# A change to a kernel

A Trainium2 kernel in Tile. Each change is traced through the code before it is run; then its result is given, and at the end why.

## The inputs

The reference program's inputs, by name, type and shape:

~~~text
L0_attn_x: float32 [1, 2048, 512]
L0_attn_w_qkv: float32 [512, 1536]
L0_attn_w_out: float32 [512, 512]
L0_attn_q_gain: float32 [16]
L0_ffn_gate_w: float32 [512, 8]
L0_ffn_w_gate: float32 [8, 512, 352]
L0_ffn_w_up: float32 [8, 512, 352]
L0_ffn_w_down: float32 [8, 352, 512]
L0_ffn_sw_gate: float32 [512, 704]
L0_ffn_sw_up: float32 [512, 704]
L0_ffn_sw_down: float32 [704, 512]
~~~

## The kernel

This version passes the check below. Parts that the changes do not touch are left out, as marked.

~~~python
from contextlib import ExitStack
import numpy as np
import concourse.bass as bass
import concourse.tile as tile
from concourse import mybir
from concourse.masks import make_causal_mask, make_identity
from concourse._compat import with_exitstack
F32 = mybir.dt.float32
AF = mybir.ActivationFunctionType
ALU = mybir.AluOpType
AX = mybir.AxisListType
PSUM = bass.MemoryType.PSUM
P = 128
S = 2048
DM = 512
NH = 16
HD = 32
NC = DM // P
QB = 512
NB = S // QB
NT = S // P
TPB = QB // P
NE = 8
HE = 352
EPS_QK = 1e-6
EPS_LN = 1e-5
MASKED = -1e30
GAIN_MAX = 40.0
def rope_table():
    half = HD // 2
    inv_freq = np.float32(10000.0) ** (-np.arange(half, dtype=np.float32) / np.float32(half))
    theta = np.arange(S, dtype=np.float32)[:, None] * inv_freq[None, :]
    return np.concatenate([np.cos(theta), np.sin(theta)], axis=1).astype(np.float32)
# ... lines 34 to 36 left out
):
    nc = tc.nc
    with (
        tc.tile_pool(name="fconst", bufs=1) as fc,
        tc.tile_pool(name="f1", bufs=1) as f1,
        tc.tile_pool(name="f2", bufs=2) as f2,
        tc.tile_pool(name="f3", bufs=3) as f3,
        tc.tile_pool(name="fps_s", bufs=2, space=PSUM) as ps_s,
        tc.tile_pool(name="fps_av", bufs=1, space=PSUM) as ps_av,
        tc.tile_pool(name="fps_m", bufs=3, space=PSUM) as ps_m,
    ):
        ones = fc.tile([P, 32], F32, name="ones")
        nc.gpsimd.memset(ones, 1.0)
        KV, Q, PR = 7, 4, 3
        taken = [0]
        def carve(n, c):
            taken[0] += n
            return mem[:, taken[0] - n : taken[0]].rearrange("p (c m) -> p c m", c=c)
# ... lines 55 to 63 left out
        def psum(name):
            if scores_idle[0]:
                lone[0] += 1
                if lone[0] % 7 in (3, 5):
                    lone[1] = ps_s.tile([P, 2, QB], F32, tag="s", name=name)
                    return lone[1][:, 0, :]
                if lone[0] % 7 in (4, 6):
                    return lone[1][:, 1, :]
            return ps_m.tile([P, QB], F32, tag="m", name=name)
        due = {}
        now = [0]
        def later(k, what):
            due.setdefault(now[0] + k, []).append(what)
        def x_transposed(t):
            def step():
                pst = psum(f"fps_xT{t}")
                for c in range(NC):
                    nc.tensor.transpose(pst[:, c * P : (c + 1) * P], xs[t][:, c * P : (c + 1) * P], ident)
                nc.scalar.copy(xT[:, t, :], pst)
            return [step]
# ... lines 84 to 87 left out
            def part(cs):
                if not ps:
                    ps.append(psum(f"fps_qkv{u}_{tl}")[:, 0 : 3 * P].rearrange("p (s m) -> p s m", s=3))
                for c in cs:
                    nc.tensor.matmul(
                        ps[0],
                        xT[:, t, c * P : (c + 1) * P],
                        wq_sb[c].rearrange("p (s m) -> p s m", s=3)[:, :, g * P : (g + 1) * P],
                        start=(c == 0),
                        stop=(c == NC - 1),
                    )
            def first():
                part((0, 1))
            def second():
                part((2, 3))
                nc.scalar.copy(qk_at[u % 2][:, tl, :].rearrange("p (s m) -> p s m", s=2), ps[0][:, 0:2, :])
                nc.scalar.copy(v_at[u % KV][:, tl, :], ps[0][:, 2, :])
                if tl == TPB - 1:
                    norm_rope(u)
            return [first, second]
        def norm_rope(u):
# ... lines 109 to 112 left out
            rn = small.tile([P, 2 * NH], F32, tag="rn", name=f"frn{u}")
# ... lines 114 to 122 left out
            def squares():
                nc.scalar.activation(sq, flat, AF.Square)
            def lengths():
                nc.vector.tensor_reduce(rn, sq.rearrange("p (h d) -> p h d", d=HD), AX.X, ALU.add)
            seed = []
            def roots():
                seed.append(inv_sqrt_seed(nc, small, rn, EPS_QK, f"frn{u}"))
            def scale():
                inv_sqrt_step(nc, small, rn, rn, EPS_QK, seed[0], f"frn{u}")
                gains4 = gain[:, 4 * g : 4 * g + 4].unsqueeze(1).to_broadcast([P, TPB, 4])
                nc.vector.tensor_tensor(rn4[:, :, 0, :], rn4[:, :, 0, :], gains4, ALU.mult)
                nc.vector.tensor_tensor(heads, heads, rn.unsqueeze(2).to_broadcast([P, 2 * NH, HD]), ALU.mult)
# ... lines 135 to 158 left out
        EARLY = 2
        def qk_transposed(u, s):
            def step():
                psr = psum(f"fps_qkT{u}_{s}")
                for tl in range(TPB):
                    nc.tensor.transpose(
                        psr[:, tl * P : (tl + 1) * P], qk_at[u % 2][:, tl, s * P : (s + 1) * P], ident
                    )
                dst = q_at[u % Q] if s == 0 else k_at[u % KV].rearrange("p t m -> p (t m)")
                if s == 0:
                    nc.vector.tensor_copy(dst, psr)
                else:
                    nc.scalar.copy(dst, psr)
                ready.add((u, s))
            return step
        res = {}
        def fetch(t):
            res[t] = f3.tile([P, DM], F32, tag="res", name=f"fres{t}")
            nc.sync.dma_start(res[t], x[0, t * P : (t + 1) * P, :])
        def project(t):
            ps = []
            def part(gs):
                if not ps:
                    ps.append(psum(f"fps_o{t}"))
                for g in gs:
                    nc.tensor.matmul(
                        ps[0], xs[t][:, g * P : (g + 1) * P], wo_sb[:, g, :], start=(g == 0), stop=(g == NC - 1)
                    )
            def first():
                part((0, 1))
            def second():
# ... lines 190 to 192 left out
                stats = small.tile([P, 6], F32, tag="ln_stats", name=f"fstats{t}")
                nc.vector.bn_stats(stats, r)
                mv = small.tile([P, 2], F32, tag="ln_mv", name=f"fmv{t}")
                nc.vector.bn_aggr(mv, stats)
                seed = []
                def normed():
                    rstd = small.tile([P, 1], F32, tag="ln_rstd", name=f"frstd{t}")
                    inv_sqrt_step(nc, small, rstd, mv[:, 1:2], EPS_LN, seed[0], f"fln{t}")
                    nc.vector.tensor_scalar(xs[t], r, mv[:, 0:1], rstd, ALU.subtract, ALU.mult)
                    nc.sync.dma_start(x1d[t * P : (t + 1) * P, :], xs[t])
                    shorts.append((now[0] + 1, gate_transposed(t), None))
                    if t + 2 < NT:
                        fetch(t + 2)
# ... lines 206 to 208 left out
        def gate_transposed(t):
            def step():
                psx = psum(f"fps_x1T{t}")
                for c in range(NC):
                    nc.tensor.transpose(psx[:, c * P : (c + 1) * P], xs[t][:, c * P : (c + 1) * P], ident)
                x1T = x1T_at[t]
                nc.scalar.copy(x1T, psx)
                x1T_done(t, x1T)
                shorts.insert(0, (now[0] + 1, gate(t, x1T), None))
            return step
        def gate(t, x1T):
            def step():
                pg = psum(f"fps_gate{t}")
                for c in range(NC):
                    nc.tensor.matmul(
                        pg[:, 0:NE], x1T[:, c * P : (c + 1) * P], gw[:, c, :], start=(c == 0), stop=(c == NC - 1)
                    )
                nc.vector.tensor_copy(logits[:, t, :], pg[:, 0:NE])
            return step
        units = [(g, b, kt) for g in range(NC) for b in range(NB) for kt in range(TPB * (b + 1))]
        NU = len(units)
# ... lines 230 to 233 left out
        def offset(n):
            g, b, kt = units[n]
            return max(0, kt * P - b * QB)
        pss = {}
        def scores(n):
# ... lines 239 to 241 left out
            pss[n] = [ps_s.tile([P, 2, QB], F32, tag="s", name=f"fps_s{n}_{j}") for j in range(2)]
# ... lines 243 to 251 left out
        def exps(n, j):
            off = offset(n)
            nc.scalar.activation(
                pr_at[n % PR][:, 2 * j : 2 * j + 2, off:], pss[n][j][:, :, off:], AF.Exp, bias=neg_gmax
            )
            if j == 1:
                del pss[n]
        def causal(n):
            g, b, kt = units[n]
            if kt >= b * TPB:
                off = offset(n)
                d = pr_at[n % PR][:, :, off : off + P]
                nc.gpsimd.affine_select(d, d, [[0, 4], [1, P]], ALU.is_ge, 0.0, base=0, channel_multiplier=-1)
        def sums(n):
# ... lines 266 to 270 left out
            if kt == 1:
                accs[g, b] = (
                    f2.tile([P, 3, QB], F32, tag="acc3", name=f"facc3_{g}_{b}"),
                    f2.tile([P, 1, QB], F32, tag="acc1", name=f"facc1_{g}_{b}"),
# ... lines 275 to 282 left out
        def values(n):
# ... lines 284 to 286 left out
            if kt == 0:
                avs[g, b] = ps_av.tile([P, QB], F32, tag="av", name=f"fps_av{g}_{b}")
# ... lines 289 to 296 left out
            if kt == TPB * b + TPB - 1:
                y = f2.tile([P, QB], F32, tag="y", name=f"fy{g}_{b}")
                nc.scalar.copy(y, avs.pop((g, b)))
                shorts.insert(0, (now[0] + 1, normalize(g, b, y), None))
        def normalize(g, b, y):
            def step():
                pm = psum(f"fps_sum{g}_{b}")
                for i in range(4):
                    acc = accs[g, b][i // 3]
                    nc.tensor.matmul(pm[32 * i : 32 * i + 32, :], ones, acc[:, i % 3, :], start=True, stop=True)
                del accs[g, b]
                rec = f1.tile([P, QB], F32, tag="rec", name=f"frec{g}_{b}")
                nc.scalar.activation(rec, pm, AF.Ln)
                nc.scalar.activation(rec, rec, AF.Exp, scale=-1.0)
                later(1, lambda: divide(rec, pm))
            def divide(rec, pm):
                nc.vector.tensor_tensor(pm, pm, rec, ALU.mult)
                nc.vector.scalar_tensor_tensor(rec, pm, -2.0, rec, ALU.add, ALU.mult)
                by_tile = lambda a: a.rearrange("p (t m) -> p t m", t=TPB)
                nc.vector.scalar_tensor_tensor(
                    xa[:, b * TPB : (b + 1) * TPB, g * P : (g + 1) * P], by_tile(y), -1.0, by_tile(rec), ALU.mult, ALU.mult
                )
                if g == NC - 1:
                    if b == 0:
                        fetch(0)
                        fetch(1)
                    queue.extend((None, project(b * TPB + tl)) for tl in range(TPB))
# ... lines 324 to 329 left out
        def may_start(u, n):
            if u is None:
                return True
            old = u - KV
            return (u < 2 or (u - 2, 1) in ready) and (old < 0 or n - 2 > last_of[old // NB * NB + NB - 1])
        def long_step(n):
            if not running:
                if not queue or not may_start(queue[0][0], n):
                    return False
                running.extend(queue.pop(0)[1])
            running.pop(0)()
            if not running and not read and (not queue or queue[0][0] is None):
                read.append(n)
                x_is_read()
            return True
        def short_step(n):
            for i, (at, step, u) in enumerate(shorts):
                if at <= n and (u is None or u < Q or n > last_of[u - Q]):
                    del shorts[i]
                    step()
                    return True
            return False
        with tc.manual_schedule():
            tiles = [(u, tl) for u in range(NB) for tl in range(TPB)]
            def tile_step(i):
                if i + 2 < NT:
                    x_transposed(i + 2)[0]()
                for step in qkv(*tiles[i]):
                    step()
# ... lines 359 to 372 left out
            while n < NU + 2 or queue or running or shorts or due:
# ... lines 374 to 387 left out
                if n < NT - EARLY * TPB:
                    tile_step(n + EARLY * TPB)
                else:
                    long_step(n)
                if 0 <= n - 2 < NU:
# ... lines 393 to 399 left out
EW = 2 * NC * HE + 3 * DM
NTILES = (2 * S + NE * (P - 1)) // P
I32 = mybir.dt.int32
def load_expert(nc, dst, g_src, u_src, d_src):
    n = NC * HE
    full = HE // P
    nc.sync.dma_start(dst[:, 0:n].rearrange("p (c h) -> p c h", c=NC), g_src.rearrange("(c p) h -> p c h", p=P))
    nc.sync.dma_start(dst[:, n : 2 * n].rearrange("p (c h) -> p c h", c=NC), u_src.rearrange("(c p) h -> p c h", p=P))
    d = dst[:, 2 * n :].rearrange("p (c m) -> p c m", c=3)
    nc.sync.dma_start(d[:, 0:full, :], d_src[0 : full * P, :].rearrange("(c p) m -> p c m", p=P))
    nc.sync.dma_start(d[0 : HE - full * P, full, :], d_src[full * P : HE, :])
def inv_sqrt(nc, pool, dst, src, eps, name):
    n = src.shape[-1]
    y = pool.tile([P, n], F32, tag=f"is_y{n}", name=f"{name}_y")
    w = pool.tile([P, n], F32, tag=f"is_w{n}", name=f"{name}_w")
    nc.vector.tensor_scalar(src, src, eps, None, ALU.add)
    nc.vector.tensor_scalar(y.bitcast(I32), src.bitcast(I32), -0.5, float(0x5F3759DF), ALU.mult, ALU.add)
    for i in range(3):
        nc.vector.tensor_tensor(w, src, y, ALU.mult)
        nc.vector.scalar_tensor_tensor(w, w, -0.5, y, ALU.mult, ALU.mult)
        nc.vector.scalar_tensor_tensor(dst if i == 2 else y, w, 1.5, y, ALU.add, ALU.mult)
def inv_sqrt_seed(nc, pool, src, eps, name):
    n = src.shape[-1]
    y = pool.tile([P, n], F32, tag=f"is_y{n}", name=f"{name}_y")
    nc.scalar.activation(y, src, AF.Ln, bias=eps)
    nc.scalar.activation(y, y, AF.Exp, scale=-0.5)
    return y
def inv_sqrt_step(nc, pool, dst, src, eps, y, name):
    n = src.shape[-1]
    w = pool.tile([P, n], F32, tag=f"is_w{n}", name=f"{name}_w")
    nc.vector.scalar_tensor_tensor(w, src, eps, y, ALU.add, ALU.mult)
    nc.vector.scalar_tensor_tensor(w, w, -0.5, y, ALU.mult, ALU.mult)
    nc.vector.scalar_tensor_tensor(dst, w, 1.5, y, ALU.add, ALU.mult)
def shared_parts(shared):
    full = 2 * HE // P * P
    cut = lambda lo, n, c: shared[:, lo : lo + n].rearrange("p (c h) -> p c h", c=c)
    n = NC * full
    return cut(0, n, NC), cut(n, n, NC), cut(2 * n, NC * P, NC), cut(2 * n + NC * P, (full // P + 1) * DM, full // P + 1)
def load_shared_expert(nc, shared, sw_gate, sw_up, sw_down):
    wg, wu, wm, wd = shared_parts(shared)
    full = 2 * HE // P * P
    half = P // 2
    by_chunk = lambda a: a.rearrange("(c p) h -> p c h", p=P)
    nc.sync.dma_start(wg, by_chunk(sw_gate[:, 0:full]))
    nc.sync.dma_start(wu, by_chunk(sw_up[:, 0:full]))
    nc.sync.dma_start(wm[:, :, 0:half], by_chunk(sw_gate[:, full:]))
    nc.sync.dma_start(wm[:, :, half:], by_chunk(sw_up[:, full:]))
    nc.sync.dma_start(wd[:, 0 : full // P, :], by_chunk(sw_down[0:full, :]))
    nc.sync.dma_start(wd[half:, full // P, :], sw_down[full:, :])
def gate_logits(tc, xs, gw, logits, ident, x1T_place, x1T_done):
    nc = tc.nc
    with tc.tile_pool(name="ps_gl", bufs=2, space=PSUM) as ps_gl:
        for t in range(NT):
            pst = ps_gl.tile([P, DM], F32, tag="x", name=f"ps_glT{t}")
            for c in range(NC):
                nc.tensor.transpose(pst[:, c * P : (c + 1) * P], xs[t][:, c * P : (c + 1) * P], ident)
            x1T = x1T_place(t)
            nc.scalar.copy(x1T, pst)
            x1T_done(t, x1T)
            pg = ps_gl.tile([P, NE], F32, tag="g", name=f"ps_gl{t}")
# ... lines 460 to 462 left out
def sparse_moe(tc, big, shared, xs, ident, logits, w_gate, w_up, w_down, x1d, x1Td, x1T_kept, idxd, yd, accd, out):
    nc = tc.nc
    NHC = (HE + P - 1) // P
    widths = [min(P, HE - c * P) for c in range(NHC)]
    with (
        tc.tile_pool(name="mconst", bufs=1) as mc,
        tc.tile_pool(name="m1", bufs=1) as m1,
        tc.tile_pool(name="m2", bufs=2) as m2,
        tc.tile_pool(name="m4", bufs=4) as m4,
        tc.tile_pool(name="m5", bufs=5) as m5,
        tc.tile_pool(name="ps_x", bufs=1, space=PSUM) as ps_x,
        tc.tile_pool(name="ps_gu", bufs=2, space=PSUM) as ps_gu,
        tc.tile_pool(name="ps_h", bufs=1, space=PSUM) as ps_h,
        tc.tile_pool(name="ps_d", bufs=2, space=PSUM) as ps_d,
    ):
        ones = mc.tile([P, P], F32, name="mones")
        nc.gpsimd.memset(ones, 1.0)
        lent_early = big[:, 5 * EW + NT // 2 * DM : 6 * EW]
        before = lent_early[:, 0:P]
        nc.gpsimd.affine_select(before, ones, [[1, P]], ALU.is_gt, 0.0, base=0, channel_multiplier=-1)
        rank = lent_early[:, P : 2 * P].rearrange("p (t e) -> p t e", t=NT)
        for e in range(NE):
            nc.gpsimd.memset(rank[:, :, e : e + 1], float(NE - e))
        table = mc.tile([P, NTILES], I32, name="table")
        nc.gpsimd.iota(table, [[P, NTILES]], base=0, channel_multiplier=0)
        tile_starts = mc.tile([P, NTILES], F32, name="tile_starts")
        nc.vector.tensor_copy(tile_starts, table)
        number = mc.tile([P, NT], I32, name="number")
        nc.gpsimd.iota(number, [[P, NT]], base=0, channel_multiplier=1)
        rows_of = mc.tile([P, NTILES], I32, name="rows_of")
        taken = [(NE - 1) * EW]
        def lent(n):
            taken[0] += n
            return big[:, taken[0] - n : taken[0]]
        CH = 6
        BT = 2
        W = BT * P
        def hidden(a):
            return a.rearrange("p (c m) -> p c m", c=CH)
        hid_lent = [hidden(lent(CH * W)) for _ in range(2)]
        spare = m1.tile([P, CH * W], F32, name="spare")
        def layer_norm(dst, src, name):
            stats = m2.tile([P, 6], F32, tag="ln_stats", name=f"stats{name}")
            nc.vector.bn_stats(stats, src)
            mv = m2.tile([P, 2], F32, tag="ln_mv", name=f"mv{name}")
            nc.vector.bn_aggr(mv, stats)
            rstd = m2.tile([P, 1], F32, tag="ln_rstd", name=f"rstd{name}")
            inv_sqrt(nc, m2, rstd, mv[:, 1:2], EPS_LN, f"ln{name}")
            nc.vector.tensor_scalar(dst, src, mv[:, 0:1], rstd, ALU.subtract, ALU.mult)
        def by_expert(name):
            return lent(NT * NE).rearrange("p (t e) -> p t e", t=NT)
        sc = by_expert("sc")
        def wide(a):
            return a.unsqueeze(2).to_broadcast([P, NT, NE])
        def reduced(src, op, name):
            r = mc.tile([P, NT], F32, name=name)
            nc.vector.tensor_reduce(r, src, AX.X, op)
            return r
        nc.vector.tensor_tensor(sc, logits, wide(reduced(logits, ALU.max, "lmax")), ALU.subtract)
        nc.scalar.activation(sc, sc, AF.Exp)
        rsum = mc.tile([P, NT], F32, name="rsum")
        nc.vector.reciprocal(rsum, reduced(sc, ALU.add, "lsum"))
        nc.vector.tensor_tensor(sc, sc, wide(rsum), ALU.mult)
        hots, tops = [], []
# ... lines 527 to 543 left out
        pc = ps_h.tile([P, 2, NE * NT], F32, tag="h", name="ps_count")
        def count():
            nc.tensor.matmul(pc[:, 0, :], before, flat, start=True, stop=True)
            nc.tensor.matmul(pc[:, 1, :], ones, flat, start=True, stop=True)
        slot_i = mc.tile([P, 2, NT], I32, name="slot_i")
        upto_flat = lent(NE * NT)
        slot_f, of_tile_f = (lent(2 * NT).rearrange("p (k t) -> p k t", k=2) for _ in range(2))
        def place():
            tot = sc.rearrange("p t e -> p (t e)")
            nc.vector.tensor_copy(tot, pc[:, 1, :])
            upto = upto_flat.rearrange("p (e t) -> p e t", e=NE)
            nc.vector.tensor_tensor_scan(
                upto_flat, chain.rearrange("p e t -> p (e t)"), tot, 0.0, ALU.mult, ALU.add
            )
            up_i = m1.tile([P, NE], I32, name="up_i")
            nc.vector.tensor_scalar(up_i, upto[:, :, NT - 1], float(P - 1), None, ALU.add)
            pos = upto
            nc.vector.tensor_tensor(upto_flat, pc[:, 0, :], upto_flat, ALU.add)
            nc.vector.tensor_tensor(upto_flat, upto_flat, tot, ALU.subtract)
            whole_i = m1.tile([P, NE], I32, name="whole_i")
            nc.vector.tensor_scalar(whole_i, up_i, 7, 7, ALU.arith_shift_right, ALU.logical_shift_left)
            whole = m1.tile([P, NE], F32, name="whole")
            nc.vector.tensor_copy(whole, whole_i)
            ends = m1.tile([P, NE], F32, name="ends")
            nc.vector.tensor_tensor_scan(ends, ones[:, 0:NE], whole, 0.0, ALU.mult, ALU.add)
            first = m1.tile([P, NE], F32, name="first_slot")
            nc.vector.tensor_tensor(first, ends, whole, ALU.subtract)
            nc.vector.tensor_tensor(pos, pos, first.unsqueeze(2).to_broadcast([P, NE, NT]), ALU.add)
            slot = slot_f
            for k in range(2):
                mine = chain
                nc.vector.tensor_tensor(mine, pos, by_e[k], ALU.mult)
                nc.vector.tensor_reduce(slot[:, k, :], mine.rearrange("p e t -> p t e"), AX.X, ALU.add)
            nc.vector.tensor_copy(slot_i, slot)
            of_tile = m1.tile([P, 2, NT], I32, name="of_tile")
            nc.vector.tensor_scalar(of_tile, slot_i, 7, None, ALU.arith_shift_right)
            nc.vector.tensor_copy(of_tile_f, of_tile)
            nc.vector.tensor_scalar(slot, slot, float(NTILES), None, ALU.mult)
            nc.vector.scalar_tensor_tensor(slot, of_tile_f, float(1 - P * NTILES), slot, ALU.mult, ALU.add)
            at = m1.tile([P, 2, NT], I32, name="slot_at")
            nc.vector.tensor_copy(at, slot)
            past = m5.tile([P, DM], F32, tag="row", name="past")[:, 0 : NTILES * (NE - 1)]
            past = past.rearrange("p (i e) -> p i e", i=NTILES)
            nc.vector.tensor_tensor(
                past,
                ends[:, 0 : NE - 1].unsqueeze(1).to_broadcast([P, NTILES, NE - 1]),
                tile_starts.unsqueeze(2).to_broadcast([P, NTILES, NE - 1]),
                ALU.is_le,
            )
            expert = tile_starts
            nc.vector.tensor_reduce(expert, past, AX.X, ALU.add)
            nc.vector.tensor_scalar(table, expert, float(EW), None, ALU.mult)
            stores = []
            for t in range(NT):
                for k in range(2):
                    store = nc.gpsimd.indirect_dma_start(
                        idxd,
                        bass.IndirectOffsetOnAxis(ap=at[:, k, t : t + 1], axis=0),
                        number[:, t : t + 1],
                        None,
                    )
                    for other in stores:
                        tc.declare_no_dep(store.ins, other.ins, reason="no two tokens have the same slot")
                    stores.append(store)
            nc.gpsimd.dma_start(rows_of, idxd.rearrange("(p i) o -> p (i o)", i=NTILES))
        def load_routed(e):
            load_expert(nc, big[:, e * EW : (e + 1) * EW], w_gate[e], w_up[e], w_down[e])
        HALF = NT // 2
        NBL = NT // BT
        wg, wu, wm, wd = shared_parts(shared)
        hids, held = {}, {}
        def block_of_x(b):
            if b < NBL // 2:
                a = x1T_kept[:, b * BT * DM : (b + 1) * BT * DM]
            else:
                n = b - NBL // 2
                a = spare[:, 0 : BT * DM] if n == 0 else big[:, (n - 1) * BT * DM : n * BT * DM]
            return a
        def read_block(b):
            n = b - NBL // 2
            nc.sync.dma_start(block_of_x(b), x1Td[:, n * BT * DM : (n + 1) * BT * DM])
        def hid_of(b):
            if b == NBL // 2 - 1:
                return hidden(spare[:, :])
            if b < NBL // 2:
                return hid_lent[b % 2]
            return hidden(big[:, (3 * BT * DM + b % 2 * CH * W) :][:, 0 : CH * W])
        def shared_up(b, j):
            x = block_of_x(b).rearrange("p (t c m) -> p t c m", t=BT, c=NC)
            hid = hid_of(b)
            name = f"s{b}_{j}"
            def product(tag, w, lo):
                ps = ps_gu.tile([P, W], F32, tag=tag, name=f"ps_{tag}{name}")
                for c in range(NC):
                    nc.tensor.matmul(
                        ps.rearrange("p (t m) -> p t m", t=BT),
                        w[:, c, lo : lo + P],
                        x[:, :, c, :],
                        start=(c == 0),
                        stop=(c == NC - 1),
                    )
                return ps
            if j < CH - 1:
                pg = product("g", wg, j * P)
                act = m2.tile([P, HE], F32, tag="h", name=f"act{name}")[:, 0:W]
                nc.scalar.activation(act, pg, AF.Silu)
                pu = product("u", wu, j * P)
                nc.vector.tensor_tensor(hid[:, j, :], pu, act, ALU.mult)
            else:
                half = P // 2
                pm = product("u", wm, 0)
                act = m2.tile([P, HE], F32, tag="h", name=f"act{name}")[:, 0:W]
                nc.scalar.activation(act[half:, :], pm[:half, :], AF.Silu)
                nc.vector.tensor_tensor(hid[half:, j, :], pm[half:, :], act[half:, :], ALU.mult)
        def shared_down(b, done):
            hid = hid_of(b)
            for tl in range(BT):
                t = b * BT + tl
                pd = ps_d.tile([P, DM], F32, tag="d", name=f"ps_ds{t}")
                for j in range(CH):
                    lo = 0 if j < CH - 1 else P // 2
                    nc.tensor.matmul(
                        pd,
                        hid[lo:, j, tl * P : (tl + 1) * P],
                        wd[lo:, j, :],
                        start=(j == 0),
                        stop=(j == CH - 1),
                    )
                done(t, pd)
        DIRECT = 2 * BT
        def row_of(t):
            if t < DIRECT:
                held[t] = xs[t]
            else:
                held[t] = m5.tile([P, DM], F32, tag="row", name=f"x1_{t}")
                nc.sync.dma_start(held[t], x1d[t * P : (t + 1) * P, :])
        def first_done(t, pd):
            x1 = held.pop(t)
            acc = m5.tile([P, DM], F32, tag="row", name=f"acc{t}") if t < DIRECT else x1
            nc.vector.tensor_tensor(acc, pd, x1, ALU.add)
            nc.sync.dma_start(accd[t * P : (t + 1) * P, :], acc)
        class Tile:
            pass
        def fetch(i):
            if i < NTILES:
                r = m5.tile([P, DM], F32, tag="row", name=f"rows{i}")
                nc.gpsimd.indirect_dma_start(
                    r, None, x1d, bass.IndirectOffsetOnAxis(ap=rows_of[:, i : i + 1], axis=0)
                )
                fetched[i] = r
        fetched = {}
        def transposed(i):
            src = fetched.pop(i)
            pst = ps_x.tile([P, NC, P], F32, tag="x", name=f"ps_xT{i}")
            for c in range(NC):
                nc.tensor.transpose(pst[:, c, :], src[:, c * P : (c + 1) * P], ident)
            xT = m2.tile([P, NC, P], F32, tag="xT", name=f"xT{i}")
            nc.any.tensor_copy(xT, pst)
            return xT
        def hidden_transposed(i, h):
            ph = ps_h.tile([P, NHC, P], F32, tag="h", name=f"ps_hT{i}")
            for c, w in enumerate(widths):
                nc.tensor.transpose(ph[:w, c, :], h[:, c * P : c * P + w], ident)
            hT = m2.tile([P, NHC, P], F32, tag="hT", name=f"hT{i}")
            nc.any.tensor_copy(hT[:, 0 : NHC - 1, :], ph[:, 0 : NHC - 1, :])
            nc.any.tensor_copy(hT[: widths[-1], NHC - 1, :], ph[: widths[-1], NHC - 1, :])
            return hT
        def down(i, hT, at_e):
            pd = ps_d.tile([P, DM], F32, tag="d", name=f"ps_dr{i}")
            for c, w in enumerate(widths):
                nc.tensor.matmul(
                    pd,
                    hT[:w, c, :],
                    big[:w, bass.ds(at_e + (2 * NC * HE + c * DM), DM)],
                    start=(c == 0),
                    stop=(c == NHC - 1),
                )
            y = m4.tile([P, DM], F32, tag="y", name=f"y{i}")
            nc.any.tensor_copy(y, pd)
            nc.sync.dma_start(yd[i * P : (i + 1) * P, :], y)
        def with_experts(t, acc):
            for k in range(2):
                y = m4.tile([P, DM], F32, tag="y", name=f"y{k}_{t}")
                nc.gpsimd.indirect_dma_start(
                    y, None, yd, bass.IndirectOffsetOnAxis(ap=slot_i[:, k, t : t + 1], axis=0)
                )
                nc.vector.scalar_tensor_tensor(acc, y, tops[k][:, t : t + 1], acc, ALU.mult, ALU.add)
        def finish(t, acc):
            layer_norm(acc, acc, t)
            nc.sync.dma_start(out[0, t * P : (t + 1) * P, :], acc)
        def read_rows(b):
            for t in range(b * BT, (b + 1) * BT):
                row_of(t)
            for t in range(b * BT - HALF, (b + 1) * BT - HALF):
                held[t] = m5.tile([P, DM], F32, tag="row", name=f"old{t}")
                nc.sync.dma_start(held[t], accd[t * P : (t + 1) * P, :])
        def early_rows(t):
            with_experts(t, held[t])
        def old_rows(t):
            acc = held.pop(t)
            with_experts(t, acc)
            finish(t, acc)
        def second_done(t, pd):
            acc = held.pop(t)
            nc.vector.tensor_tensor(acc, pd, acc, ALU.add)
            finish(t, acc)
        with tc.manual_schedule(engines={mybir.EngineType.PE, mybir.EngineType.SP}):
            loads = {(0, 0): 0, (0, 3): 1, (1, 0): 2, (1, 3): 3, (2, 0): 4, (2, 3): 6, (3, 1): 7, (3, 5): 5}
            for b in range(NBL // 2):
                for j in range(CH):
                    shared_up(b, j)
                    if j == 0:
                        if b > 0:
# ... lines 757 to 764 left out
            for i in range(3):
                fetch(i)
            xT = transposed(0)
            shared_down(NBL // 2 - 1, first_done)
            read_block(NBL // 2)
            prev = None
            for i in range(NTILES):
                fetch(i + 3)
                at_e = nc.tensor.value_load(table[0:1, i : i + 1], min_val=0, max_val=(NE - 1) * EW)
                gu = []
                for kind, at in (("g", 0), ("u", NC * HE)):
                    ps = ps_gu.tile([P, HE], F32, tag=kind, name=f"ps_{kind}r{i}")
                    for c in range(NC):
                        nc.tensor.matmul(
                            ps,
                            xT[:, c, :],
                            big[:, bass.ds(at_e + (at + c * HE), HE)],
                            start=(c == 0),
                            stop=(c == NC - 1),
                        )
                    if kind == "g":
                        h = m2.tile([P, HE], F32, tag="h", name=f"h{i}")
                        nc.scalar.activation(h, ps, AF.Silu)
                        if prev is not None:
                            hT = hidden_transposed(prev[0], prev[1])
                        if i + 1 < NTILES:
                            next_xT = transposed(i + 1)
                    else:
                        nc.vector.tensor_tensor(h, ps, h, ALU.mult)
                if prev is not None:
                    down(prev[0], hT, prev[2])
                prev = (i, h, at_e)
                xT = next_xT
            work = {}
            for b in range(NBL // 2, NBL):
                first = b * BT
                work[b] = [lambda t=first + k: early_rows(t) for k in range(BT)]
                work[b] += [lambda t=first - HALF + k: old_rows(t) for k in range(BT)]
            for b in range(NBL // 2, NBL):
                for j in range(CH):
                    shared_up(b, j)
                    if j == 0:
                        if b == NBL // 2:
                            hT = hidden_transposed(prev[0], prev[1])
                            down(prev[0], hT, prev[2])
                        else:
                            shared_down(b - 1, second_done)
                        read_rows(b)
                        if b + 1 < NBL:
                            read_block(b + 1)
                    elif work[b]:
                        work[b].pop(0)()
            shared_down(NBL - 1, second_done)
def general_attention(tc, mem, more, x1d, xs, wq_sb, wo_sb, gain, rope_sb, ident, pow_mh, layer_norm, small):
    nc = tc.nc
    with (
        tc.tile_pool(name="aconst2", bufs=1) as ac,
        tc.tile_pool(name="pp", bufs=6) as pp,
        tc.tile_pool(name="ps_s", bufs=5, space=PSUM) as ps_s,
        tc.tile_pool(name="ps_av", bufs=1, space=PSUM) as ps_av,
        tc.tile_pool(name="ps_m", bufs=2, space=PSUM) as ps_m,
    ):
        mask = ac.tile([P, P], F32, name="mask")
# ... lines 828 to 831 left out
        ] for i in range(2))
        def turn(at, n, t, w):
            return more[:, at + t % n * w : at + (t % n + 1) * w]
        sq_at = mem[:, 2 * NB * NC * QB : 2 * NB * NC * QB + 2 * DM]
        qks, qTs = {}, {}
        def qkv(t):
            b, tl = divmod(t, TPB)
            pst = ps_m.tile([P, QB], F32, tag="m", name=f"ps_xT{t}")
            for c in range(NC):
                nc.tensor.transpose(pst[:, c * P : (c + 1) * P], xs[t][:, c * P : (c + 1) * P], ident)
            xT = turn(0, 2, t, DM).rearrange("p (c m) -> p c m", c=NC)
            nc.vector.tensor_copy(xT.rearrange("p c m -> p (c m)"), pst)
            qk = turn(2 * DM, 2, t, 2 * DM)
            for s in range(3):
                psq = ps_m.tile([P, QB], F32, tag="m", name=f"ps_qkv{t}_{s}")
                for c in range(NC):
                    nc.tensor.matmul(
                        psq,
                        xT[:, c, :],
                        wq_sb[c][:, s * DM : (s + 1) * DM],
                        start=(c == 0),
                        stop=(c == NC - 1),
                    )
                dst = qk[:, s * DM : (s + 1) * DM] if s < 2 else vn[b][:, tl, :]
                nc.scalar.copy(dst, psq)
            sq = sq_at
            nc.gpsimd.tensor_tensor(sq, qk, qk, ALU.mult)
            rn = small.tile([P, 2 * NH], F32, tag="rn", name=f"rn{t}")
            nc.vector.tensor_reduce(rn, sq.rearrange("p (h d) -> p h d", d=HD), AX.X, ALU.add)
            nc.gpsimd.tensor_scalar(rn, rn, EPS_QK, None, ALU.add)
            nc.gpsimd.tensor_tensor(rn, rn, pow_mh, ALU.pow)
            nc.gpsimd.tensor_tensor(rn[:, 0:NH], rn[:, 0:NH], gain, ALU.mult)
# ... lines 864 to 880 left out
        def qk_transposed(t):
            b, tl = divmod(t, TPB)
            qk = qks.pop(t)
            qTs[t] = turn(6 * DM, 3, t, DM).rearrange("p (c m) -> p c m", c=NC)
            for s, dst in ((0, qTs[t]), (1, kT[b][:, :, tl * P : (tl + 1) * P])):
                psr = ps_m.tile([P, NC, P], F32, tag="m", name=f"ps_qkT{t}_{s}")
                for g in range(NC):
                    at = s * DM + g * P
                    nc.tensor.transpose(psr[:, g, :], qk[:, at : at + P], ident)
                nc.vector.tensor_copy(dst, psr)
        sums, yT, avs = {}, {}, {}
        def probabilities(t, g, i):
            b, tl = divmod(t, TPB)
            r = slice(32 * i, 32 * i + 32)
            if i == 0:
                sums[t, g] = small.tile([P, 4, NB], F32, tag="sums", name=f"sums{t}_{g}")
            mx = small.tile([P, NB], F32, tag="mx", name=f"mx{t}_{g}_{i}")
            st = []
            for j in range(b + 1):
                w = QB if j < b else (tl + 1) * P
                ps = ps_s.tile([P, QB], F32, tag="s", name=f"ps_s{t}_{g}_{i}_{j}")
# ... lines 902 to 911 left out
            if b > 0:
                nm = small.tile([P, 1], F32, tag="nm", name=f"nm{t}_{g}_{i}")
# ... lines 914 to 916 left out
            for j, (ps, w) in enumerate(st):
                e = pp.tile([P, QB], F32, tag="p", name=f"p{t}_{g}_{i}_{j}")
# ... lines 919 to 923 left out
        def values(t, g, i, pr):
            b, tl = divmod(t, TPB)
            h = 4 * g + i
            if i == 0:
                avs[t, g] = ps_av.tile([P, P], F32, tag="av", name=f"ps_av{t}_{g}")
            av = avs[t, g]
            for j, (e, w) in enumerate(pr):
                pm = ps_m.tile([P, QB], F32, tag="m", name=f"ps_pT{t}_{g}_{i}_{j}")
                for at in range(0, w, P):
                    nc.tensor.transpose(pm[:, at : at + P], e[:, at : at + P], ident)
                pT = pp.tile([P, QB], F32, tag="pT", name=f"pT{t}_{g}_{i}_{j}")
# ... lines 935 to 948 left out
            rec = small.tile([P, 4], F32, tag="rec", name=f"rec{t}_{g}")
# ... lines 950 to 954 left out
            wide = small.tile([P, 4, HD], F32, tag="wide", name=f"wide{t}_{g}")
            nc.gpsimd.tensor_copy(wide, rec.unsqueeze(2).to_broadcast([P, 4, HD]))
            pm = ps_m.tile([P, QB], F32, tag="m", name=f"ps_rec{t}_{g}")
            nc.tensor.transpose(pm[:, 0:P], wide.rearrange("p h d -> p (h d)"), ident)
            recT = small.tile([P, P], F32, tag="recT", name=f"recT{t}_{g}")
            nc.any.tensor_copy(recT, pm[:, 0:P])
            nc.vector.tensor_tensor(yT[t][:, g, :], avs.pop((t, g)), recT, ALU.mult)
        def project(t):
            y = yT.pop(t)
            po = ps_m.tile([P, QB], F32, tag="m", name=f"ps_o{t}")
            for c in range(NC):
                nc.tensor.matmul(po, y[:, c, :], wo_sb[:, c, :], start=(c == 0), stop=(c == NC - 1))
            nc.vector.tensor_tensor(xs[t], po, xs[t], ALU.add)
            layer_norm(xs[t], xs[t])
            nc.sync.dma_start(x1d[t * P : (t + 1) * P, :], xs[t])
# ... lines 970 to 973 left out
        last = None
# ... lines 975 to 1006 left out
):
    nc = tc.nc
    const = ctx.enter_context(tc.tile_pool(name="const", bufs=1))
    small = ctx.enter_context(tc.tile_pool(name="small", bufs=4))
    nc.scalar.preload_act_table_set("natural_log_exp_and_others")
    ident = const.tile([P, P], F32, name="ident")
    make_identity(nc, ident)
    pow_mh = const.tile([P, 32], F32, name="pow_mh")
    nc.gpsimd.memset(pow_mh, -0.5)
    big = const.tile([P, NE * EW], F32, name="big")
    shared = const.tile([P, 2 * EW], F32, name="shared")
    gw = const.tile([P, NC, NE], F32, name="gw")
    logits = const.tile([P, NT, NE], F32, name="logits")
    taken = [NE * EW]
    def carve(n):
        taken[0] -= n
        return big[:, taken[0] : taken[0] + n]
    xa = carve(NT * DM).rearrange("p (t m) -> p t m", t=NT)
    xs = [xa[:, t, :] for t in range(NT)]
    dram = ctx.enter_context(tc.tile_pool(name="dram", bufs=1, space=bass.MemoryType.DRAM))
    x1d = dram.tile([S, DM], F32, name="x1d")
    x1Td = dram.tile([P, NT // 2 * DM], F32, name="x1Td")
    idxd = dram.tile([NTILES * P, 1], I32, name="idxd")
    yd = dram.tile([NTILES * P, DM], F32, name="yd")
    accd = dram.tile([S // 2, DM], F32, name="accd")
    x1T_kept = big[:, 5 * EW : 5 * EW + NT // 2 * DM]
    def x1T_done(t, a):
        n = t - NT // 2
        if n >= 0:
            nc.sync.dma_start(x1Td[:, n * DM : (n + 1) * DM], a)
    def layer_norm(dst, src):
        stats = small.tile([P, 6], F32, tag="ln_stats", name="ln_stats")
        nc.vector.bn_stats(stats, src)
        mv = small.tile([P, 2], F32, tag="ln_mv", name="ln_mv")
        nc.vector.bn_aggr(mv, stats)
        rstd = small.tile([P, 1], F32, tag="ln_rstd", name="ln_rstd")
        nc.gpsimd.tensor_scalar(rstd, mv[:, 1:2], EPS_LN, None, ALU.add)
        nc.gpsimd.tensor_tensor(rstd, rstd, pow_mh[:, 0:1], ALU.pow)
        nc.vector.tensor_scalar(dst, src, mv[:, 0:1], rstd, ALU.subtract, ALU.mult)
    def load_shared():
        load_shared_expert(nc, shared, sw_gate, sw_up, sw_down)
    with tc.tile_pool(name="aconst", bufs=1) as ac, tc.tile_pool(name="asmall", bufs=3) as asmall:
        gain = ac.tile([P, NH], F32, name="gain")
        nc.sync.dma_start(gain, q_gain.partition_broadcast(P))
        wq_sb = [carve(3 * DM) for _ in range(NC)]
        def load_x(b):
            for t in range(b * TPB, (b + 1) * TPB):
                nc.sync.dma_start(xs[t], x[0, t * P : (t + 1) * P, :])
        def load_w(g):
            cols = slice(g * P, (g + 1) * P)
            for c in range(NC):
                nc.sync.dma_start(
                    wq_sb[c].rearrange("p (s m) -> p s m", s=3)[:, :, cols],
                    w_qkv[c * P : (c + 1) * P, :].rearrange("p (s m) -> p s m", s=3)[:, :, cols],
                )
# ... lines 1062 to 1066 left out
        rope_sb = ac.tile([P, NT, HD], F32, name="rope_sb")
# ... lines 1068 to 1075 left out
        zero = ac.tile([P, NTILES], I32, name="zero")
# ... lines 1077 to 1079 left out
        gabs = ac.tile([P, NH], F32, name="gabs")
        nc.vector.scalar_tensor_tensor(gabs, gain, -1.0, gain, ALU.mult, ALU.max)
        neg_gmax = ac.tile([P, 1], F32, name="neg_gmax")
        nc.vector.tensor_reduce(neg_gmax, gabs, AX.X, ALU.max, negate=True)
        small_gain = ac.tile([P, 1], F32, name="small_gain")
        nc.vector.tensor_scalar(small_gain, neg_gmax, -GAIN_MAX, None, ALU.is_ge)
        choice = ac.tile([P, 1], mybir.dt.int32, name="choice")
# ... lines 1087 to 1099 left out
            def x1T_place(t):
                n = t if t < NT // 2 else t % 4
                return (x1T_kept if t < NT // 2 else mem)[:, n * DM : (n + 1) * DM]
            gate_logits(tc, xs, gw, logits, ident, x1T_place, x1T_done)
    sparse_moe(tc, big, shared, xs, ident, logits, w_gate, w_up, w_down, x1d, x1Td, x1T_kept, idxd, yd, accd, out)
_INS = [
# ... lines 1106 to 1117 left out
_OUTS = [((1, S, DM), "float32")]
def kernel(**inputs):
# ... lines 1120 to 1128 left out
    for name, a in given.items():
        arrays[f"in_{name}_dram"] = a
        args.append(
            nc.dram_tensor(f"in_{name}_dram", a.shape, _mybir.dt.from_np(a.dtype), kind="ExternalInput").ap()
        )
    for i, (shape, dtype) in enumerate(_OUTS):
        dt = _mybir.dt.from_np(_np.dtype(dtype))
        args.append(nc.dram_tensor(f"out_{i}_dram", shape, dt, kind="ExternalOutput").ap())
# ... lines 1137 to 1142 left out
~~~

## The check

Each version is built for the chip and then run in the instruction-level simulator with its race detector on. The run must end, and the outputs must be finite and agree with the reference within bounds. A version can fail by a data race, a semaphore race, a deadlock, NaN or inf, wrong values, a read of memory that it has not written, or a refusal by the build. The simulator fills memory that was never written with NaN and refuses most reads of bytes that still belong to an earlier tile. Tile gives a tile its slot at its first write; tiles of one tag take their slots in the order in which the code first writes them, while other ready work may be reordered; a deadlock over slots is found when the kernel is built. The race detector takes semaphore waits and drains, with what follows from them, as order. Queue order serves between TensorE's matmuls and transposes, except in the row-tile case below; on another engine it does not order a compute instruction's write after an earlier compute instruction's read, whatever the distance. It also counts as data races, when nothing orders them, two engines on one PSUM bank and 32-partition quadrant, reads included; two matmuls from different row tiles of one tiling mode into one bank and quadrant; and two Pool instructions in which different Q7 cores both read or both write the same 16 partitions, the cores being counted from each operand's start partition. A wait on an engine's compute instruction covers its earlier compute instructions. Most reads of SBUF or PSUM bytes last written under another tensor's name are refused, padding included.

## Change 1, to the kernel above

~~~diff
--- before.py
+++ after.py
@@ -399,6 +399,7 @@
                 n += 1
 EW = 2 * NC * HE + 3 * DM
 NTILES = (2 * S + NE * (P - 1)) // P
+USUAL = 2 * S // P + NE // 2
 I32 = mybir.dt.int32
 def load_expert(nc, dst, g_src, u_src, d_src):
     n = NC * HE
@@ -546,6 +547,8 @@
             nc.tensor.matmul(pc[:, 0, :], before, flat, start=True, stop=True)
             nc.tensor.matmul(pc[:, 1, :], ones, flat, start=True, stop=True)
         slot_i = mc.tile([P, 2, NT], I32, name="slot_i")
+        many_i = mc.tile([P, 1], I32, name="many_i")
+        more = many_i[0:1, 0:1]
         upto_flat = lent(NE * NT)
         slot_f, of_tile_f = (lent(2 * NT).rearrange("p (k t) -> p k t", k=2) for _ in range(2))
         def place():
@@ -569,6 +572,9 @@
             first = m1.tile([P, NE], F32, name="first_slot")
             nc.vector.tensor_tensor(first, ends, whole, ALU.subtract)
             nc.vector.tensor_tensor(pos, pos, first.unsqueeze(2).to_broadcast([P, NE, NT]), ALU.add)
+            many = m1.tile([P, 1], F32, name="many")
+            nc.vector.tensor_scalar(many, ends[:, NE - 1 : NE], float(USUAL * P), None, ALU.is_gt)
+            nc.vector.tensor_copy(many_i, many)
             slot = slot_f
             for k in range(2):
                 mine = chain
@@ -685,12 +691,9 @@
         class Tile:
             pass
         def fetch(i):
-            if i < NTILES:
-                r = m5.tile([P, DM], F32, tag="row", name=f"rows{i}")
-                nc.gpsimd.indirect_dma_start(
-                    r, None, x1d, bass.IndirectOffsetOnAxis(ap=rows_of[:, i : i + 1], axis=0)
-                )
-                fetched[i] = r
+            r = m5.tile([P, DM], F32, tag="row", name=f"rows{i}")
+            nc.gpsimd.indirect_dma_start(r, None, x1d, bass.IndirectOffsetOnAxis(ap=rows_of[:, i : i + 1], axis=0))
+            fetched[i] = r
         fetched = {}
         def transposed(i):
             src = fetched.pop(i)
@@ -767,34 +770,43 @@
             xT = transposed(0)
             shared_down(NBL // 2 - 1, first_done)
             read_block(NBL // 2)
-            prev = None
-            for i in range(NTILES):
-                fetch(i + 3)
-                at_e = nc.tensor.value_load(table[0:1, i : i + 1], min_val=0, max_val=(NE - 1) * EW)
-                gu = []
-                for kind, at in (("g", 0), ("u", NC * HE)):
-                    ps = ps_gu.tile([P, HE], F32, tag=kind, name=f"ps_{kind}r{i}")
-                    for c in range(NC):
-                        nc.tensor.matmul(
-                            ps,
-                            xT[:, c, :],
-                            big[:, bass.ds(at_e + (at + c * HE), HE)],
-                            start=(c == 0),
-                            stop=(c == NC - 1),
-                        )
-                    if kind == "g":
-                        h = m2.tile([P, HE], F32, tag="h", name=f"h{i}")
-                        nc.scalar.activation(h, ps, AF.Silu)
-                        if prev is not None:
-                            hT = hidden_transposed(prev[0], prev[1])
-                        if i + 1 < NTILES:
-                            next_xT = transposed(i + 1)
-                    else:
-                        nc.vector.tensor_tensor(h, ps, h, ALU.mult)
-                if prev is not None:
-                    down(prev[0], hT, prev[2])
-                prev = (i, h, at_e)
-                xT = next_xT
+            def routed(todo, first_xT):
+                prev, xT = None, first_xT
+                for i in todo:
+                    if i + 3 in todo:
+                        fetch(i + 3)
+                    at_e = nc.tensor.value_load(table[0:1, i : i + 1], min_val=0, max_val=(NE - 1) * EW)
+                    for kind, at in (("g", 0), ("u", NC * HE)):
+                        ps = ps_gu.tile([P, HE], F32, tag=kind, name=f"ps_{kind}r{i}")
+                        for c in range(NC):
+                            nc.tensor.matmul(
+                                ps,
+                                xT[:, c, :],
+                                big[:, bass.ds(at_e + (at + c * HE), HE)],
+                                start=(c == 0),
+                                stop=(c == NC - 1),
+                            )
+                        if kind == "g":
+                            h = m2.tile([P, HE], F32, tag="h", name=f"h{i}")
+                            nc.scalar.activation(h, ps, AF.Silu)
+                            if prev is not None:
+                                hT = hidden_transposed(prev[0], prev[1])
+                            if i + 1 in todo:
+                                next_xT = transposed(i + 1)
+                        else:
+                            nc.vector.tensor_tensor(h, ps, h, ALU.mult)
+                    if prev is not None:
+                        down(prev[0], hT, prev[2])
+                    prev = (i, h, at_e)
+                    xT = next_xT
+                return prev
+            prev = routed(range(USUAL), xT)
+            with tc.If(nc.values_load(more, min_val=0, max_val=1, skip_runtime_bounds_check_because="it is a comparison") > 0):
+                for i in range(USUAL, NTILES):
+                    fetch(i)
+                last = routed(range(USUAL, NTILES), transposed(USUAL))
+                hT = hidden_transposed(last[0], last[1])
+                down(last[0], hT, last[2])
             work = {}
             for b in range(NBL // 2, NBL):
                 first = b * BT
~~~

### Trace

1. The diff, hunk by hunk.
 - `USUAL = 2 * S // P + NE // 2`: a constant beside `NTILES`.
 - `many_i` in pool `mc` ([P, 1] I32) and its view `more = many_i[0:1, 0:1]`.
 - In `place`: `many` in `m1`, a comparison on `ends[:, NE - 1 : NE]`, a copy to `many_i`.
 - `fetch`: the guard `if i < NTILES` goes; tag "row" of `m5` (5 slots).
 - The routed loop becomes `routed(todo, first_xT)`. It is called for `range(USUAL)`, then for the rest inside `tc.If`. Tags touched: "g", "u" (2 banks each), "x", "h" in PSUM (1 each), "d" (2), SBUF "h", "xT", "hT" (2 each), "y" (4), "row" (5).

2. Constants. `NTILES` = (4096 + 8·127) // 128 = 5112 // 128 = 39. `USUAL` = 32 + 4 = 36. The tail is tiles 36, 37, 38. The flag asks `ends[7] > 4608`. `whole` is each count rounded up to 128, so `ends[7]` is a multiple of 128. A value of 4608 fills tiles 0 to 35 exactly; the next value, 4736, sets the flag. Strict `is_gt` is the right comparison.

3. The flag's bytes. `ends` is written by `nc.vector.tensor_tensor_scan(ends, ones[:, 0:NE], whole, ...)` before the new line. `many` is 0.0 or 1.0 in fp32, and the copy gives exact int32 0 or 1. Partition 0 holds the total because `pc[:, 1, :]` comes from `ones` as stationary operand, so every partition has the full counts. All three operands are in SBUF and start at partition 0, legal for VectorE. The two new Vector operations are back to back, and the second reads what the first wrote; the Trainium skill warns that such a read without a semaphore is stale on silicon. Here `many` is an ordinary tile, so that dependency is tracked and gets its wait. The call to `place` is in left-out lines; `rows_of`, which the printed fetches read, is also filled only there, so it runs before the routed loop.

4. The fetches. Before the loop `fetch(0..2)`. At i = 0, 3 is in `range(36)`, so `fetch(3)`. At i = 32, `fetch(35)`. At i = 33, 36 is not in the range. So rows 0 to 35 are fetched and each is popped once: `transposed(0)` outside, `transposed(i + 1)` up to i = 34. In the tail, rows 36, 37 and 38 are fetched at once; `transposed(36)` is the argument, and 37 and 38 follow inside. At i = 36, i + 3 = 39 is not in the range. Nothing is fetched out of bounds despite the lost guard.

5. The "row" tag. Are there three free slots at the If? Row 35 is read by the PE transposes in iteration 34. The earlier `held` tiles end in `first_done`, whose store to `accd` is issued before `routed`. `read_rows` comes after the If with four tiles, and by then rows 36 to 38 are consumed. Five slots suffice.

6. The "h" tag is the sharp one: `prev = (35, h35, at_e)` is read only after the If, by `hidden_transposed(prev[0], prev[1])`. So h35 keeps one of two slots throughout the tail. Does h37 get a slot?
 - h34 is released by `hidden_transposed` in iteration 35; h36 takes that slot.
 - h37's first write is the Silu of tile 37. Its slot must come from h36, whose last reader is `hidden_transposed(36)`, written after the Silu in the code.
 - TensorE's fixed order is g37 matmuls, transposes of h36, transposes for xT38, u37 matmuls. The h36 transposes need h36, `ident` and the single bank of `ps_h`; none needs h37.
 - h36 is therefore read and released while the Silu waits; h37 then takes the slot, and its multiply follows the u37 matmuls.
 - For h38 the same with h37. At the end of the branch, `hidden_transposed(last[0], last[1])` releases h38.
 - `shared_up(4, 0)` writes `act4_0` into the free slot, and h35 is transposed next on TensorE.
 No cycle forms, provided slots are handed out from a free pool and not by strict rotation. The pool description is a free pool, and the first-write order of h36, h37, h38, act4_0 is kept.

7. The other tags in the tail. `ph` has one bank: the copy of ph35's predecessor is finished work, and ph36, ph37, ph38 alternate with their copies to `hT`. `pst` has one bank: xT36's copy precedes xT37's transposes. "xT": xT36 and xT37 are live at i = 36, and xT38 takes xT36's slot. When is that free? transposed(38) is ahead of u37, but xT36 was last read by u36, earlier on TensorE. "d" gets pd36, pd37, pd38 and then pd35, each evacuated to "y" and stored. No holder of these waits for something after the If.

8. Could something before the If need a slot that is freed only after it, since the block is scheduled as a unit? The only tile of these tags kept across it is h35, and the write of h35 needs h33's slot, released in iteration 34. Nothing else is held.

9. Register values. at_e of tile 35 is loaded before the If on TensorE and used after it by `down`. The branch loads three more values of its own. `at_e + (2 * NC * HE + c * DM)` for tile 35 is first formed after the branch, so no expression created only in the branch is reused. Register space: one value more than before stays live.

10. Branch not taken: yd rows 4608 to 4991 stay unwritten. The gathers use `slot_i`, taken from `slot` before it is scaled for `at`. A slot is below `ends[7]` ≤ 4608 in that case, so no unwritten row is read. Branch taken: rows 36 to 38 are computed as before; yd35 is stored after yd38, to different rows. The gathers in `early_rows` come later, and the stores to `yd` are ordered before them as accesses to one DRAM tile.

11. Overwrites of experts. `read_block(5)` writes `big[0 : 1024]`; it is issued on SP after `read_rows(4)`, behind the If and behind `down(35)`; the dynamic slices of `big` in the g matmuls carry the dependency. `read_block(4)` fills `spare`, which the tail never touches.

12. Space in bytes per partition: `big` 139264, `shared` 34816, `spare` 6144, "row" 10240, "y" 8192, "xT" 4096, "hT" 3072, "h" 2816, small constants 1280, `mones` and four small tables about 576. That is 210496. The remaining printed small tiles, padded to 32 bytes, add about 1.5 KiB, new ones included. The sum is near 212000 of about 212,800, with lines 527 to 543 left out. Growth is 64 bytes; the total cannot be completed. This stays an open but small risk.

13. Python names. `next_xT` is set at the first trip of both calls, because todo has more than one element. `hT` in `routed` is set before `down` reads it whenever `prev` exists. `more` and `last` collide with nothing in `sparse_moe`. `gu` was unused.

14. Weighing. No certain fault appears. The riskiest access is h37's write while h35 is held across the branch; `hT = hidden_transposed(prev[0], prev[1])` in iteration 37, independent of h37 on TensorE, closes it. What remains is the close space total, and a conditional block inside a manual schedule. The forecast is a pass.

Verdict before the run: it passes the check (chance of passing: 70 in 100).

### Result

The version deadlocked.

~~~text
DeadlockException: Deadlock detected!
Tile h36_19004 (needed by I-18970, BassTileConditionalBlock from kernel.py::804) is waiting for a slot of tag 'h' of pool 'm2' (bufs=2); only 1 of that tag's slots is held (by h35_18941), but this control-flow block can't start until as many are free as its body uses.
If the tiles on a line above must be live at the same time, raise bufs= for their tag or give some of them another tag.
  line 1149, in kernel: with _tile.TileContext(nc) as tc:
~~~

## Trying a fix

The message says that the block holding the first write of `h36` cannot start: tag 'h' of `m2` has 2 slots, `h35` holds 1, and the block needs as many free at entry as its body uses. The body writes `h36`, `h37` and `h38`, so it wants both. `prev = routed(range(USUAL), xT)` returns tile 35 unfinished; its reader, `hidden_transposed(prev[0], prev[1])`, stands after the new `tc.If`. The block waits for `h35`, whose release waits behind the block. Slot reuse inside the body cannot help. The added `with tc.If` line sets this off. A repair must transpose `h35` before entry. A third buffer would meet a body with three tiles and one still held. Finishing tile 35 inside would lose it when the branch is not taken.

~~~diff
--- before.py
+++ after.py
@@ -802,4 +802,6 @@
                 return prev
             prev = routed(range(USUAL), xT)
+            hT = hidden_transposed(prev[0], prev[1])
+            down(prev[0], hT, prev[2])
             with tc.If(nc.values_load(more, min_val=0, max_val=1, skip_runtime_bounds_check_because="it is a comparison") > 0):
                 for i in range(USUAL, NTILES):
@@ -817,8 +819,5 @@
                     shared_up(b, j)
                     if j == 0:
-                        if b == NBL // 2:
-                            hT = hidden_transposed(prev[0], prev[1])
-                            down(prev[0], hT, prev[2])
-                        else:
+                        if b > NBL // 2:
                             shared_down(b - 1, second_done)
                         read_rows(b)
~~~

With tile 35 finished first, both 'h' slots can empty before the block, and its `hT`, 'd' and 'y' tiles also drain through work written earlier. The fetched rows 0 to 35 are consumed, and `read_rows` comes later. The patch adds no bytes and no tile. What remains is a second fault that the deadlock hid: the registers, or the dependencies of `yd` and `big` across a branch that may be skipped. A pass is more likely than not. Chance of passing: 77 in 100.

The patched version passed the check.

The run confirms that the message's deadlock is gone; the patched version was not run on a chip. The patch cures the fault. Moving `down` as well frees `hT35`, though no run tested either call alone. `shared_up(NBL // 2, 0)` no longer stands between the multiply that completes `h35` and its transposes. "A repair must transpose `h35` before entry" is too strong: the message also offers a larger `bufs` or another tag, each at a cost in space. The sentence on a third buffer is untested, since no run shows how many slots the body would use with three.

## Why change 1 failed

The rule that decides the case is stated by the message: a control-flow block starts only when as many slots of a tag are free as its body uses. The `If` is scheduled as one unit, so `h35`, whose reader stands behind it, cannot be released inside it. Before change 1 the same late drain of `prev` was harmless, because no control-flow block stood between the last routed tile and its reader; TensorE's written order was enough.

On a chip. The build stops while the instructions are being ordered, so no program exists and nothing reaches a chip.

The trace in hindsight. Step 6 found the right holder, "h35 keeps one of two slots throughout the tail", and then let `h36`, `h37` and `h38` rotate through the other slot one instruction at a time. That assumes that slots inside a conditional are granted as in straight-line code.

Step 8 raised the unit rule but asked only what the code before the If needs, not what the block needs at entry. Writing down the tiles held across `tc.If` against `tc.tile_pool(name="m2", bufs=2)` would have shown one slot free for a body whose three "h" tiles use both. Step 14 repeated the same closure.

Step 12 also miscounted: `mones` is 512 bytes, and `table`, `tile_starts`, `number` and `rows_of` add 532, so 1044 before padding rather than 576. This does not bear on the result, and the patched version, which adds no tile, was built.

To carry over. When a control-flow block such as `tc.If` is put into Tile code, list for each tag the tiles written before the block whose last reader comes after it, and check that the slots free at entry cover what the whole body uses. This is not the number of its tiles: the patched body still writes three "h" tiles and builds with two slots. A trace that hands out slots tile by tile inside the body does not answer this.
